# A change to a kernel

A Trainium2 kernel in raw Bass. Each change is traced through the code before it is run; then its result is given, and at the end why.

## The inputs

The reference program's inputs, by name, type and shape:

~~~text
L0_attn_hidden_states: float32 [8, 256, 256]
L0_attn_Wi: float32 [256, 256]
L0_attn_Wf: float32 [256, 256]
L0_attn_Wg: float32 [256, 256]
L0_attn_g_norm_weight: float32 [256]
L0_attn_Wo: float32 [256, 256]
L0_ffn_gate_w: float32 [8, 256]
L0_ffn_router_bias: float32 [8]
L0_ffn_W1: float32 [8, 256, 176]
L0_ffn_W3: float32 [8, 256, 176]
L0_ffn_W2: float32 [8, 176, 256]
L0_ffn_sw1: float32 [352, 256]
L0_ffn_sw3: float32 [352, 256]
L0_ffn_sw2: float32 [256, 352]
L1_attn_Wq: float32 [256, 256]
L1_attn_bq: float32 [256]
L1_attn_Wk: float32 [256, 256]
L1_attn_bk: float32 [256]
L1_attn_Wv: float32 [256, 256]
L1_attn_bv: float32 [256]
L1_attn_Wo: float32 [256, 256]
L1_attn_bo: float32 [256]
L1_ffn_gate_w: float32 [256, 16]
L1_ffn_expert_bias: float32 [16]
L1_ffn_shared_gate_w: float32 [256, 128]
L1_ffn_shared_up_w: float32 [256, 128]
L1_ffn_shared_down_w: float32 [128, 256]
L1_ffn_experts_gate_up: float32 [16, 256, 256]
L1_ffn_experts_down: float32 [16, 128, 256]
~~~

## The kernel

This version passes the check below. Parts that the changes do not touch are left out, as marked.

~~~python
import numpy as np
import concourse.bass as bass
from concourse import mybir
from contextlib import ExitStack
F32 = mybir.dt.float32
F16 = mybir.dt.float16
I32 = mybir.dt.int32
ALU = mybir.AluOpType
ACT = mybir.ActivationFunctionType
AX = mybir.AxisListType
P = 128
# ... lines 12 to 20 stand in the diff
T = B * S
NTT = T // P
GT = 4
NG = NTT // GT
# ... lines 25 to 28 left out
SCORE_SCALE = 0.5
# ... lines 30 to 34 left out
def list_chunks(m):
    full = [(0, i, min(LINE, m.FULL - i), i) for i in range(0, m.FULL, LINE)]
# ... lines 37 to 39 left out
        self.E, self.H, self.SH = experts, hidden, shared
        self.FULL = -(-((2 * T - 1) // HALF - experts) // 2)
        self.TILES = self.FULL + experts
# ... lines 43 to 46 left out
MOE0 = Moe(8, 176, 352)
MOE1 = Moe(16, 128, 128)
MAXE = 16
Q = 32
def macaron_kernel(nc, a, out):
    ctx = ExitStack()
    with ctx:
        def sb(name, shape, dt=F32):
            return ctx.enter_context(nc.sbuf_tensor(name, shape, dt))
        def sem(name):
# ... lines 57 to 63 stand in the diff
        ones16 = sb("ones16", [P, P], F16)
        before16 = sb("before16", [P, P], F16)
        iota = sb("iota", [P, P])
        tokens16 = sb("tokens16", [P, NTT], F16)
# ... lines 68 to 78 stand in the diff
        w2_at = sb("w2", [P, MOE1.E * D])
        LAYERS = {}
        for n, m in (("f0", MOE0), ("f1", MOE1)):
# ... lines 82 to 100 left out
        mv = sb("mv", [P, NTT, 2])
        sd = sb("sd", [P, NTT])
        rs = sb("rs", [P, NTT])
# ... lines 104 to 110 stand in the diff
            def __init__(self):
                self.at = 0
# ... lines 113 to 133 left out
        f_oh = [c(NTT * MAXE), c(NTT * MAXE)]
        f_m16 = c(NG, (GT + 1) * MAXE, dt=F16)
        f_pos = c(GT * MAXE)
        f_carry = [c(MAXE) for _ in range(2)]
# ... lines 138 to 148 stand in the diff
        f_cum = c(MAXE + 1)
        f_bound = c(2, MAXE + 1)
        f_own = c(MAXE)
        f_rest = c(MAXE)
        f_base = c(2, MAXE)
# ... lines 154 to 189 stand in the diff
        g_si = [c(GW) for _ in range(KD)]
        g_t1 = [c(GW) for _ in range(KD)]
        g_o = [c(GW) for _ in range(KD)]
# ... lines 193 to 199 left out
        c.at = tiles_at
# ... lines 201 to 206 left out
        mx = [c(2) for _ in range(2)]
        nm = [c(2) for _ in range(2)]
# ... lines 209 to 215 stand in the diff
        x_in = [sem(f"x_in{g}") for g in range(NG)]
        loads = {}
        order = [("const", [(ident, a["ident"]), (ones, a["ones"]), (ones16, a["ones16"]),
# ... lines 219 to 238 left out
        def load_now(eng, name):
            for dst, src in dict(order)[name]:
                full = dst[tuple(slice(None) for _ in dst.shape)]
                eng.dma_start(full, src).then_inc(loads[name][0], 16)
# ... lines 243 to 245 left out
        numbers_set = sem("numbers_set")
# ... lines 247 to 255 left out
        def count(name, total):
            if name not in made:
                made[name], left_at[name] = sem(name), 0
# ... lines 259 to 265 stand in the diff
            nd = BY_DVE[kind]
            copies = 2 * NG
            totals = dict(stats=NTT, aggr=NG, stdev=NG, rstd=NG, xn_dve=NG * nd, xn_act=NG * (GT - nd),
# ... lines 269 to 272 left out
            if kind != "h":
                totals["shift"] = totals["rstd"]
            lists = {}
            if mixes:
# ... lines 277 to 287 stand in the diff
                             y_in=[32] * (2 * NG))
            elif kind == "h":
# ... lines 290 to 303 left out
        for number, kind in enumerate(kinds):
# ... lines 305 to 320 left out
        def normalised(eng, s, g, t):
            nd = s["nd"]
            if t < nd:
# ... lines 324 to 331 stand in the diff
            held = g - HELD[s["kind"]]
            return bank[(6, 7)[half] if held < 0 or held % 2 == 0 else (2, 4)[half]]
# ... lines 334 to 344 left out
        def _(sp):
            x_dram = a["x"].rearrange("(g t p) d -> g p t d", g=NG, p=P)
            def load_x(g):
                sp.dma_start(X[:, g * GT:(g + 1) * GT, :], x_dram[g]).then_inc(x_in[g], 16)
# ... lines 349 to 361 left out
            for n, s in enumerate(stages):
                if not s["mixes"]:
                    continue
                tiles = LAYERS[s["kind"]]["m"].TILES
                E = LAYERS[s["kind"]]["m"].E
                if s["prev"] is None:
                    sp.wait_ge(*s["ends"](1))
                    _, ends = nc.values_load_multi_w_load_instructions(
                        f_end[0:1, 0:E], engines=(mybir.EngineType.SP,), min_val=0, max_val=E * SPACE - P,
                        skip_runtime_bounds_check_because="an expert has at most as many rows as there are tokens")
                    for e in range(E):
                        sp.dma_start(x_rows[bass.ds(ends[e], P), :], zeros[:, :]).then_inc(s["filled"].sem, 16)
                m = LAYERS[s["kind"]]["m"]
                rows = [{}, {}]
                def starts(which, first, n, at):
                    _, got = nc.values_load_multi_w_load_instructions(
# ... lines 378 to 382 left out
                def load_rows(j):
# ... lines 384 to 387 left out
                    if j == 0:
                        if s["prev"] is None:
                            sp.wait_ge(*s["filled"](16 * E))
# ... lines 391 to 403 stand in the diff
                    load_rows(j)
                for q in range(R):
                    sp.wait_ge(*s["y_out"][q](16 * turns(tiles, q)))
# ... lines 407 to 418 stand in the diff
            last = stages[-1]
            out_t = out.rearrange("(u t p) d -> u p t d", t=2, p=P)
            for u in range(2 * NG):
                sp.wait_ge(*last["x_new"](2 * (u + 1)))
                sp.dma_start(out_t[u], X[:, 2 * u:2 * u + 2, :]).then_inc(out_stored, 16)
            sp.wait_ge(out_stored, 16 * 2 * NG)
        @block.gpsimd
        def _(pool):
            for n in LAYERS:
                pool.memset(LAYERS[n]["router"][:, :, :], 0.0).then_inc(routers_set, 1)
            pool.memset(epsc[:, :], EPS).then_inc(eps_set, 1)
            pool.memset(zeros[:, :], 0.0).then_inc(zeros_set, 1)
# ... lines 431 to 448 left out
            for n, s in enumerate(stages):
                if not s["mixes"]:
                    continue
                tiles = LAYERS[s["kind"]]["m"].TILES
                for g in range(NG):
                    pool.wait_ge(*s["slotted"](g + 1))
                    if n == 2 and g == 0:
                        pool.wait_ge(regions_zero[0], 16 * MOE0.E)
                    if n == 3 and g == 0:
                        pool.wait_ge(regions_zero[1], 16 * (MAXE - MOE0.E))
                    for i in range(GT * g, GT * (g + 1)):
# ... lines 460 to 467 stand in the diff
                if follows and follows["kind"] == "a":
                    for b in range(B):
                        span = slice(BT * b, BT * (b + 1))
                        pool.wait_ge(*follows["xn_act"](BT * (b + 1)))
                        pool.wait_ge(*follows["exp"](2 * BT * (b + 4)))
                        pool.tensor_tensor(X[:, span, :], X[:, span, :], abo[:, :].unsqueeze(1).broadcast_to((P, BT, D)),
                                           ALU.add).then_inc(follows["bo"].sem, 1)
        @block.scalar
        def _(act):
            act.wait_ge(eps_set, 1)
            act.activation(unused[:, :], epsc[:, :], ACT.Sqrt)
            def stdev(s, g):
                act.wait_ge(*s["aggr"](g + 1))
                act.activation(sd[:, bass.ds(g * GT, GT)], mv[:, bass.ds(g * GT, GT), 1], ACT.Sqrt,
                               bias=epsc[:, :]).then_inc(s["stdev"].sem, 1)
# ... lines 483 to 489 stand in the diff
                act.wait_ge(*s["aggr"](n + 1))
                act.activation(sd[:, first:end], mv[:, first:end, 1], ACT.Sqrt, bias=epsc[:, :]).then_inc(s["stdev"].sem, 1)
# ... lines 492 to 498 stand in the diff
                at = (GT * g + 2 * h) * P
# ... lines 500 to 589 left out
            def recurrence(s):
                def first(g):
# ... lines 592 to 602 left out
                        act.activation(g_si[c], i, ACT.Sigmoid).then_inc(s["si"].sem, 1)
# ... lines 604 to 616 left out
                def second(g):
# ... lines 618 to 636 left out
            def attention(s):
# ... lines 638 to 648 left out
                def exps(b, c):
                    for h in range(2):
# ... lines 651 to 654 left out
                        for q in range(BT):
                            act.activation(pm[h][:, q, :], bank[2 + h][:, q * S:(q + 1) * S], ACT.Exp,
                                           scale=SCORE_SCALE, bias=nm[h][:, q:q + 1],
# ... lines 658 to 720 left out
        def _(pe):
# ... lines 722 to 756 left out
            def positions(s, g):
# ... lines 758 to 760 left out
                marks = f_m16[:, g, 0:(GT + 1) * E]
# ... lines 762 to 767 left out
                last.then_inc(s["pos_psum"].sem, 1)
            def mixture(s):
# ... lines 770 to 794 left out
                            last.then_inc(s["down"].sem, 1)
# ... lines 796 to 812 stand in the diff
                    if g and nk > 1:
# ... lines 814 to 835 left out
                if nk > 1:
# ... lines 837 to 840 left out
                    pe.wait_ge(*s["experts"](1))
# ... lines 842 to 852 left out
                def xT(j):
                    q = j % R
                    pe.wait_ge(*s["row_in"][q](16 * rows_due(m, j, q)))
# ... lines 856 to 862 stand in the diff
                    _, got = nc.values_load_multi_w_load_instructions(
                        f_eid[0:1, which, first:first + n], engines=(mybir.EngineType.PE,), min_val=0, max_val=E - 1,
# ... lines 865 to 881 left out
                    last.then_inc(s["r_up"].sem, 1)
# ... lines 883 to 890 stand in the diff
                        last = pe.transpose(bank[4 + q % 2][0:kp, k * P:(k + 1) * P],
                                            hh[q % 2][:, k * kp:(k + 1) * kp], ident[:, :])
                    last.then_inc(s["r_hT_psum"].sem, 1)
                def down(j):
                    q = j % R
                    pe.wait_ge(*s["r_hT"](j + 1))
                    if j >= 2:
                        pe.wait_ge(*s["r_y"](j - 1))
                    for k, kp in enumerate(m.KH):
                        for lanes, e in whose(j):
                            last = pe.matmul(bank[6 + q % 2][lanes, 0:D], hT[q % 2][0:kp, k, lanes],
# ... lines 902 to 909 stand in the diff
                            experts(*chunk)
# ... lines 911 to 1130 left out
        def _(dve):
            def constants():
                loaded(dve, "const")
                for n in LAYERS:
                    below_region(n)
                dve.tensor_scalar(region[:, :], iota[:, 0:MAXE], float(SPACE), None, ALU.mult).then_inc(numbers_set, 1)
# ... lines 1137 to 1148 stand in the diff
            def shared_add(s, g):
                for h in range(2):
                    dve.wait_ge(*s["down"](GT * g + 2 * (h + 1)))
                    for t in (2 * h, 2 * h + 1):
                        i = GT * g + t
                        dve.scalar_tensor_tensor(X[:, i, :], down_bank(s, g, h)[:, t % 2 * D:(t % 2 + 1) * D], 0.5, X[:, i, :],
                                                 ALU.mult, ALU.add).then_inc(s["shared_added"].sem, 1)
# ... lines 1156 to 1161 left out
                for u in (2 * g, 2 * g + 1):
                    combine_pair(s, u)
# ... lines 1164 to 1170 stand in the diff
                    dve.scalar_tensor_tensor(X[:, i, :], Y2[:, i, :], wts[:, 1, i:i + 1], X[:, i, :],
                                             ALU.mult, ALU.add).then_inc(s["x_new"].sem, 1)
# ... lines 1173 to 1179 left out
            def statistics(s, first, end):
                for i in range(first, end):
                    dve.bn_stats(st[:, i, :], X[:, i, :]).then_inc(s["stats"].sem, 1)
# ... lines 1183 to 1190 left out
            def unit(s, n):
                first, end = UNITS[n]
# ... lines 1193 to 1196 left out
            def unit_scales(s, n):
                span = slice(*UNITS[n])
                dve.wait_ge(*s["stdev"](n + 1))
                dve.reciprocal(rs[:, span], sd[:, span]).then_inc(s["rstd"].sem, 1)
                dve.wait_ge(*s["rstd"](n + 1))
                dve.scalar_tensor_tensor(shift[:, span], mv[:, span, 0], -1.0, rs[:, span],
                                         ALU.mult, ALU.mult).then_inc(s["shift"].sem, 1)
            def scales(s, g):
                span = slice(GT * g, GT * (g + 1))
                dve.wait_ge(*s["stdev"](g + 1))
                dve.reciprocal(rs[:, span], sd[:, span]).then_inc(s["rstd"].sem, 1)
                dve.wait_ge(*s["rstd"](g + 1))
                dve.scalar_tensor_tensor(shift[:, span], mv[:, span, 0], -1.0, rs[:, span],
# ... lines 1210 to 1216 stand in the diff
                dve.wait_ge(*s["stdev"](g + 1))
                dve.reciprocal(rs[:, span], sd[:, span]).then_inc(s["rstd"].sem, 1)
                dve.wait_ge(*s["rstd"](g + 1))
                normalise(s, g)
            def routing(s):
                L = LAYERS[s["kind"]]
                m = L["m"]
                E, nk, NT = m.E, len(m.KS), m.TILES
                steps = [0]
                def chain(ins):
                    steps[0] += 1
                    ins.then_inc(s["route"].sem, 1)
                    dve.wait_ge(*s["route"](steps[0]))
                def by_expert(ap, g=0):
                    return ap[:, g * GT * E:(g + 1) * GT * E].rearrange("p (t e) -> p t e", e=E)
# ... lines 1232 to 1238 left out
                def carry(g):
                    return f_carry[g % 2][:, 0:E] if g else region[:, 0:E]
                def choose(g, first=True, second=True):
                    span = slice(GT * g, GT * (g + 1))
                    if first:
# ... lines 1244 to 1249 left out
                        chain(dve.tensor_tensor(sel, by_expert(f_score, g),
                                                L["bias"][:, :].unsqueeze(1).broadcast_to((P, GT, E)), ALU.add))
# ... lines 1252 to 1258 stand in the diff
                        chain(dve.tensor_reduce(least, tmp, AX.X, ALU.min))
                        chain(dve.tensor_tensor(one, numbers, over_experts(least), ALU.is_equal))
                        if k == 0:
                            chain(dve.scalar_tensor_tensor(sel, one, -BIG, sel, ALU.mult, ALU.add))
                    if second:
                        dve.tensor_tensor(f_m16[:, g, 0:GT * E].rearrange("p (t e) -> p t e", e=E), by_expert(f_oh[0], g),
                                          by_expert(f_oh[1], g), ALU.add).then_inc(s["both"].sem, 1)
                def place(g):
                    span = slice(GT * g, GT * (g + 1))
                    dve.wait_ge(*s["pos_psum"](g + 1))
# ... lines 1269 to 1273 left out
                    dve.tensor_copy(slots[:, :, span], f_slotf[:, :, span]).then_inc(s["slotted"].sem, 1)
                    dve.tensor_tensor(f_carry[(g + 1) % 2][:, 0:E], carry(g), scores_bank(s, g)[:, P + GT * E:P + (GT + 1) * E],
                                      ALU.add).then_inc(s["carried"].sem, 1)
                    dve.wait_ge(*s["carried"](g + 1))
                def tile_lists():
                    if s["prev"] is None:
                        dve.tensor_copy(f_end[:, 0:E], carry(NG)).then_inc(s["ends"].sem, 1)
                    full, half = f_tilf[:, 0, 0:E], f_tilf[:, 1, 0:E]
                    own, rest, base, pick, prod = f_own[:, 0:E], f_rest[:, 0:E], f_base[:, :, 0:E], f_pick[:, :, 0:E], f_prod[:, :, 0:E]
# ... lines 1283 to 1292 left out
                    dve.tensor_scalar(f_past[:, :, 0:E + 1], f_bound[:, :, 0:E + 1], tokens[:, 0:1], None, ALU.is_lt)
                    chain(dve.scalar_tensor_tensor(base[:, 1, :], past_first[:, 0:E], 1.0 / HALF, f_bound[:, 1, 0:E], ALU.mult, ALU.subtract))
# ... lines 1295 to 1312 stand in the diff
                        chain(dve.tensor_tensor(every, oh[k], score, ALU.mult))
                        chain(dve.tensor_reduce(tall[:, k, :], every, AX.X, ALU.add))
# ... lines 1315 to 1317 left out
                    else:
                        chain(dve.tensor_scalar(f_sum, f_sum, 1e-20, None, ALU.add))
# ... lines 1320 to 1386 stand in the diff
                        kp = m.KS[c]
                        dve.wait_ge(*s["silu"](n + 1))
                        if n >= HTS:
                            dve.wait_ge(*s["down"](GT * ((n - HTS) // nk + 1)))
# ... lines 1391 to 1398 stand in the diff
                m = L["m"]
# ... lines 1400 to 1407 stand in the diff
                def finish(g):
# ... lines 1409 to 1443 left out
                tile_lists()
# ... lines 1445 to 1464 stand in the diff
                    if j >= 2:
                        dve.wait_ge(*s["r_hT_psum"](j - 1))
                    dve.tensor_tensor(hh[q % 2][:, 0:m.H], sg[q % 2][:, 0:m.H], bank[2 + q % 2][:, m.H:2 * m.H],
                                      ALU.mult).then_inc(s["r_hid"].sem, 1)
                def hidT(j):
# ... lines 1470 to 1473 left out
                    for k, kp in enumerate(m.KH):
# ... lines 1475 to 1489 stand in the diff
                    if a == m.FULL:
                        hidT(a - 1)
# ... lines 1492 to 1497 stand in the diff
                    split_pair(a)
                weights()
                shared_hidden(HELD_UP[nk], NG * nk)
# ... lines 1501 to 1507 stand in the diff
                        n = KD * g + c
                        dve.wait_ge(*s["si"](n + 1))
                        dve.tensor_tensor(g_t1[c], g_si[c], bank[2 + (3 * n + 1) % 4][:, :], ALU.mult).then_inc(s["t1"].sem, 1)
                        dve.wait_ge(*s["t1"](n + 1))
                        dve.tensor_tensor(g_t1[c], g_t1[c], g_in[c], ALU.mult).then_inc(s["t2"].sem, 1)
# ... lines 1513 to 1518 left out
                def back(g):
                    for c in range(KD):
                        n = KD * g + c
                        dve.wait_ge(*s["so"](n + 1))
                        dve.tensor_tensor(g_so[c], g_o[c], g_so[c], ALU.mult).then_inc(s["t3"].sem, 1)
# ... lines 1524 to 1528 left out
                def output_scales(half):
                    span = slice(2 * GT * half, 2 * GT * (half + 1))
# ... lines 1531 to 1556 left out
            def attention(s):
# ... lines 1558 to 1579 left out
                def weights(b, c):
# ... lines 1581 to 1636 left out
                def arrive(n):
                    first, end = UNITS[n]
# ... lines 1639 to 1676 left out
def kernel(**inputs):
# ... lines 1678 to 1682 left out
    def rows(w):
        n = -(-w.shape[0] // P)
        full = np.zeros((n * P, w.shape[1]), w.dtype)
        full[:w.shape[0]] = w
        return on_partitions(full)
    arrays = dict(constants())
    arrays["x"] = np.ascontiguousarray(v["L0_attn_hidden_states"].reshape(T, D))
    f0, f1, h, at = "L0_ffn_", "L1_ffn_", "L0_attn_", "L1_attn_"
# ... lines 1691 to 1720 left out
~~~

## The check

Each version is built for the chip and then run in the instruction-level simulator with its race detector on. The run must end, and the outputs must be finite and agree with the reference within bounds. A version can fail by a data race, a semaphore race, a deadlock, NaN or inf, wrong values, a read of memory that it has not written, or a refusal by the build. The simulator fills memory that was never written with NaN and refuses most reads of bytes that still belong to an earlier tile.

## Change 1, to the kernel above

~~~diff
--- before.py
+++ after.py
@@ -12,9 +12,10 @@
 HALF = P // 2
 D = 256
 KD = D // P
+LINE = 16
+ROW = D + LINE
+TOKEN, OWNER = D, D + 1
 R = 8
-LINE = 16
-BACK = 64
 SPACE = 2048 + P
 B, S = 8, 256
 BT = S // P
@@ -57,7 +58,7 @@
             return ctx.enter_context(nc.semaphore(name))
         X = sb("X", [P, NTT, D])
         XT = sb("XT", [P, KD, T])
-        XN = sb("XN", [P, NTT, D])
+        XN = sb("XN", [P, NTT, ROW])
         Y2 = sb("Y2", [P, NTT, D])
         ident = sb("ident", [P, P])
         ones = sb("ones", [P, P])
@@ -68,11 +69,10 @@
         tokens = sb("tokens", [P, NTT])
         lane_of = sb("lane_of", [P, 1])
         past_first = sb("past_first", [P, MAXE])
-        at_first = {n: sb(n + "_at_first", [P, m.E]) for n, m in (("f0", MOE0), ("f1", MOE1))}
         spare = sb("spare", [P, MOE1.TILES])
         below = {n: sb(n + "_below", [P, m.E]) for n, m in (("f0", MOE0), ("f1", MOE1))}
         region = sb("region", [P, MAXE])
-        zeros = sb("zeros", [P, D])
+        zeros = sb("zeros", [P, ROW])
         epsc = sb("epsc", [P, 1])
         unused = sb("unused", [P, 1])
         w13_at = sb("w13", [P, KD * MOE1.E * 2 * MOE1.H])
@@ -104,7 +104,7 @@
         shift = sb("shift", [P, NTT])
         wts = sb("wts", [P, 2, NTT])
         slots = sb("slots", [P, 2, NTT], I32)
-        closed_slots = sb("closed_slots", [P, 2, NTT], I32)
+        upper = sb("upper", [P, 1])
         ARENA = 14400
         arena = sb("arena", [P, ARENA])
         class Carve:
@@ -138,11 +138,6 @@
         f_top = c(2, NTT)
         f_sum = c(NTT)
         f_slotf = c(2, NTT)
-        f_adj = c(2, NTT)
-        f_hi = c(2, NTT, dt=I32)
-        f_lo = c(2, NTT, dt=I32)
-        f_hif = c(2, NTT)
-        f_lof = c(2, NTT)
         f_cnt = c(MAXE, dt=I32)
         f_til = c(2, MAXE, dt=I32)
         f_tilf = c(2, MAXE)
@@ -154,36 +149,30 @@
         f_past = c(2, MAXE + 1)
         f_pick = c(2, MAXE)
         f_prod = c(2, MAXE)
-        f_list = c(4)
-        f_edge = c(MAXE, 3)
-        f_level = c(3 * MAXE + 1)
-        f_rise = c(3 * MAXE)
+        f_sums = c(2)
+        f_ends = c(1)
+        f_list = c(3)
+        f_diag = c(3, HALF)
+        f_spread = c(2, HALF)
+        f_fixed = c(2, MAXE)
+        f_lane = c(2, 48)
+        f_off = c(48)
+        f_mine = c(4)
+        f_dest = c(4)
         f_eid = c(2, 48, dt=I32)
         f_start = c(2, 48, dt=I32)
         f_end = c(MAXE, dt=I32)
         tiles_at = c.at
-        xs = [c(D) for _ in range(R)]
+        xs = c(R, ROW)
         xsT = [c(KD, P) for _ in range(2)]
         sg = [c(176) for _ in range(2)]
         hh = [c(176) for _ in range(2)]
         hT = [c(2, P) for _ in range(2)]
-        f_wide = arena[:, c.at:c.at + 2 * NTT * 3 * MAXE]
         ys = [c(D) for _ in range(R)]
-        f_map = c(2, 48)
-        f_full = c(48)
-        f_empty = c(48)
-        f_second = c(48)
         f_rows = c(48, dt=I32)
         f_sg = [c(GW) for _ in range(2)]
         HTS = 9
         f_HT = c(HTS, GW)
-        marked = Y2[:, :, :].rearrange("p t d -> p (t d)").bitcast(F16)
-        f_lo16, f_hi16, f_tok16 = [], [], []
-        at = 0
-        for k in range(2):
-            for made_of, w in ((f_lo16, P), (f_hi16, 48), (f_tok16, 48)):
-                made_of.append(marked[:, at:at + NTT * w].rearrange("p (t w) -> p t w", t=NTT))
-                at += NTT * w
         c = Carve()
         g_keep = [c(GW) for _ in range(KD)]
         g_in = [c(GW) for _ in range(KD)]
@@ -209,7 +198,7 @@
         sm = [c(2) for _ in range(2)]
         ri = [c(2) for _ in range(2)]
         bank = [ctx.enter_context(nc.psum_tensor(f"bank{i}", [P, 512], F32)) for i in range(8)]
-        x_rows = nc.dram_tensor("slot_rows", (MAXE * SPACE, D), F32, kind="Internal").ap()
+        x_rows = nc.dram_tensor("slot_rows", (MAXE * SPACE, ROW), F32, kind="Internal").ap()
         y_slots = nc.dram_tensor("result_slots", (MOE1.TILES * P, D), F32, kind="Internal").ap()
         y_rows = {n: nc.dram_tensor(n + "_result_rows", (2 * T + L["m"].TILES * P, D), F32, kind="Internal").ap()
                   for n, L in LAYERS.items()}
@@ -259,7 +248,7 @@
             got = Count(made[name], left_at[name])
             left_at[name] += total
             return got
-        ROUTE_STEPS = 113
+        ROUTE_STEPS = 101
         BY_DVE = {"f0": 2, "f1": 0, "h": GT, "a": 0}
         UNITS = [(0, 2), (2, 4), (4, 6), (6, 8), (8, 12), (12, 16)]
         def stage(number, kind, prev):
@@ -277,11 +266,11 @@
                 m = LAYERS[kind]["m"]
                 nk, tiles = len(m.KS), m.TILES
                 totals |= dict(combined1=NTT, slotted=NG, rows_out=16 * 2 * NTT, rl_psum=NG, rl_copied=NG, lg_psum=NG, scored=NG,
-                               route=ROUTE_STEPS, both=NG, carried=NG, pos_psum=NG, listed=1, list_psum=1, experts=1, starts=1, closed=1,
+                               route=ROUTE_STEPS + 3 * (tiles // 4), both=NG, carried=NG, pos_psum=NG, listed=1, list_psum=1, experts=1, starts=1,
                                up=NG * nk, silu=NG * nk, hid=NG * nk, down=NTT, shared_added=NTT)
                 if prev is None:
                     totals |= dict(ends=1, filled=16 * m.E)
-                totals |= dict(marks=2, map_psum=1, map_copied=1, rows=1)
+                totals |= dict(dest=tiles // 4)
                 totals |= {k: tiles for k in ("r_xT_psum", "r_xT", "r_up", "r_silu", "r_hid", "r_hT_psum",
                                               "r_hT", "r_down", "r_y")}
                 lists = dict(row_in=[16 * rows_due(m, tiles - 1, q) for q in range(R)], y_out=[16 * turns(tiles, q) for q in range(R)],
@@ -324,8 +313,6 @@
                 eng.wait_ge(*s["xn_dve"](nd * g + t + 1))
             else:
                 eng.wait_ge(*s["xn_act"]((GT - nd) * g + t - nd + 1))
-        MAP_STEP = 5
-        map_bank = bank[4 + (MAP_STEP - 1) % 2]
         HELD = {"f0": 2, "f1": 0}
         HELD_UP = {len(MOE0.KS): 11, len(MOE1.KS): NG}
         def down_bank(s, g, half):
@@ -391,13 +378,15 @@
                         sp.wait_ge(*s["rows_out"](16 * 2 * NTT))
                     if j >= R:
                         sp.wait_ge(*s["r_xT_psum"](j - R + 1))
+                        if j % 4 == 0:
+                            sp.wait_ge(*s["dest"]((j - R) // 4 + 1))
                     if j < m.FULL:
-                        sp.dma_start(xs[q], x_rows[bass.ds(rows[0][j], P), :]).then_inc(s["row_in"][q].sem, 16)
+                        sp.dma_start(xs[:, q, :], x_rows[bass.ds(rows[0][j], P), :]).then_inc(s["row_in"][q].sem, 16)
                     else:
                         e = j - m.FULL
-                        sp.dma_start(xs[q][HALF:P, :], x_rows[e * SPACE:e * SPACE + HALF, :]
+                        sp.dma_start(xs[HALF:P, q, :], x_rows[e * SPACE:e * SPACE + HALF, :]
                                      ).then_inc(s["row_in"][q].sem, 16)
-                        sp.dma_start(xs[q][0:HALF, :], x_rows[bass.ds(rows[1][e], HALF), :]
+                        sp.dma_start(xs[0:HALF, q, :], x_rows[bass.ds(rows[1][e], HALF), :]
                                      ).then_inc(s["row_in"][q].sem, 16)
                 sp.wait_ge(*s["starts"](1))
                 for j in range(tiles):
@@ -407,12 +396,12 @@
                 first = y_rows[s["kind"]][0:T, :].rearrange("(u t p) d -> u p t d", t=2, p=P)
                 second = y_rows[s["kind"]][T:2 * T, :].rearrange("(u t p) d -> u p t d", t=2, p=P)
                 for u in range(2 * NG):
-                    sp.dma_start(XN[:, 2 * u:2 * u + 2, :], first[u]).then_inc(s["y_in"][u].sem, 16)
+                    sp.dma_start(XN[:, 2 * u:2 * u + 2, 0:D], first[u]).then_inc(s["y_in"][u].sem, 16)
                     sp.dma_start(Y2[:, 2 * u:2 * u + 2, :], second[u]).then_inc(s["y_in"][u].sem, 16)
                 if s["prev"] is None:
                     for e in range(MAXE):
                         sp.dma_start(x_rows[e * SPACE:(e + 1) * SPACE, :].rearrange("(t p) d -> p t d", p=P),
-                                     zeros[:, :].unsqueeze(1).broadcast_to((P, SPACE // P, D))
+                                     zeros[:, :].unsqueeze(1).broadcast_to((P, SPACE // P, ROW))
                                      ).then_inc(regions_zero[e // MOE0.E], 16)
                 if s["kind"] == "f0" and stages[n + 1]["kind"] == "f1":
                     load_now(sp, "f1_experts")
@@ -460,8 +449,9 @@
                         in_turn(s, g, i - GT * g)
                         for k in range(2):
                             scatter(x_rows, slots[:, k, i:i + 1], XN[:, i, :], s["rows_out"])
-                pool.wait_ge(*s["rows"](1))
                 for j in range(tiles):
+                    if j % 4 == 0:
+                        pool.wait_ge(*s["dest"](j // 4 + 1))
                     pool.wait_ge(*s["r_y"](j + 1))
                     scatter(y_rows[s["kind"]], f_rows[:, j:j + 1], ys[j % R], s["y_out"][j % R])
                 follows = stages[n + 1] if n + 1 < len(stages) else None
@@ -483,7 +473,7 @@
             def normalise(s, g):
                 act.wait_ge(*s["shift"](g + 1))
                 for i in range(GT * g + s["nd"], GT * (g + 1)):
-                    act.activation(XN[:, i, :], X[:, i, :], ACT.Identity, scale=rs[:, i:i + 1],
+                    act.activation(XN[:, i, 0:D], X[:, i, :], ACT.Identity, scale=rs[:, i:i + 1],
                                    bias=shift[:, i:i + 1]).then_inc(s["xn_act"].sem, 1)
             def unit_stdev(s, n):
                 first, end = UNITS[n]
@@ -492,7 +482,7 @@
             def unit_normalise(s, n):
                 act.wait_ge(*s["shift"](n + 1))
                 for i in range(*UNITS[n]):
-                    act.activation(XN[:, i, :], X[:, i, :], ACT.Identity, scale=rs[:, i:i + 1],
+                    act.activation(XN[:, i, 0:D], X[:, i, :], ACT.Identity, scale=rs[:, i:i + 1],
                                    bias=shift[:, i:i + 1]).then_inc(s["xn_act"].sem, 1)
             def copy_pair(s, g, h, b):
                 act.wait_ge(*s["xT_psum"](2 * g + h + 1))
@@ -796,17 +786,9 @@
                 def tile_lists():
                     pe.wait_ge(*s["listed"](1))
                     placed(s, NG)
-                    for k in range(4):
-                        last = pe.transpose(bank[7][0:1, k * P:(k + 1) * P], f_list[:, k:k + 1], ident[:, :])
+                    last = pe.matmul(bank[7][:, 0:3 * HALF], ones[:, :], f_diag[:, :, :].rearrange("p c j -> p (c j)"),
+                                     start=True, stop=True)
                     last.then_inc(s["list_psum"].sem, 1)
-                def slot_tokens():
-                    pe.wait_ge(*s["marks"](2))
-                    pe.wait_ge(*s["r_hT"](MAP_STEP - 2))
-                    for k in range(2):
-                        for i in range(NTT):
-                            last = pe.matmul(map_bank[:, 2 * P + k * m.TILES:2 * P + (k + 1) * m.TILES], f_lo16[k][:, i, :],
-                                             f_tok16[k][:, i, 0:m.TILES], start=(i == 0), stop=(i == NTT - 1))
-                    last.then_inc(s["map_psum"].sem, 1)
                 for g in range(EARLY if early(s) else 0, NG):
                     if not (early(s) and g == EARLY):
                         transpose_pairs(s, g, (0, 1))
@@ -856,7 +838,7 @@
                     if j >= 2:
                         pe.wait_ge(*s["r_xT"](j - 1))
                     for k in range(KD):
-                        last = pe.transpose(bank[q % 2][:, k * P:(k + 1) * P], xs[q][:, k * P:(k + 1) * P], ident[:, :])
+                        last = pe.transpose(bank[q % 2][:, k * P:(k + 1) * P], xs[:, q, k * P:(k + 1) * P], ident[:, :])
                     last.then_inc(s["r_xT_psum"].sem, 1)
                 chosen = [{}, {}]
                 def experts(which, first, n, at):
@@ -883,8 +865,6 @@
                 def hid(j):
                     q = j % R
                     pe.wait_ge(*s["r_hid"](j + 1))
-                    if j == MAP_STEP - 1:
-                        pe.wait_ge(*s["map_copied"](1))
                     if j >= 2:
                         pe.wait_ge(*s["r_hT"](j - 1))
                     for k, kp in enumerate(m.KH):
@@ -902,8 +882,6 @@
                                              L["w2"][k][:, e, :], start=(k == 0), stop=(k == len(m.KH) - 1))
                     last.then_inc(s["r_down"].sem, 1)
                 def full_tile(j):
-                    if j == MAP_STEP:
-                        slot_tokens()
                     up(j)
                     for chunk in list_chunks(m):
                         if chunk[3] and chunk[3] == j + 3:
@@ -1137,12 +1115,12 @@
                 dve.tensor_copy(tokens[:, :], tokens16[:, :]).then_inc(numbers_set, 1)
                 dve.wait_ge(numbers_set, 2 + len(LAYERS))
                 dve.tensor_scalar(lane_of[:, :], tokens[:, 0:1], 1.0, None, ALU.subtract).then_inc(numbers_set, 1)
+                dve.tensor_scalar(upper[:, :], tokens[:, 0:1], float(HALF), None, ALU.is_gt).then_inc(numbers_set, 1)
                 dve.tensor_scalar(past_first[:, :], region[:, :], float(HALF), None, ALU.add).then_inc(numbers_set, 1)
-                for n in LAYERS:
-                    m = LAYERS[n]["m"]
-                    dve.tensor_scalar(at_first[n][:, :], iota[:, 0:m.E], float(P - SPACE), float(P * (m.FULL - BACK) + HALF),
-                                      ALU.mult, ALU.add).then_inc(numbers_set, 1)
-                dve.wait_ge(numbers_set, 4 + 2 * len(LAYERS))
+                dve.memset(XN[:, :, D:ROW], 0.0).then_inc(numbers_set, 1)
+                dve.wait_ge(numbers_set, 6 + len(LAYERS))
+                dve.tensor_scalar(XN[:, :, TOKEN], tokens[:, :], float(T), None, ALU.add).then_inc(numbers_set, 1)
+                dve.wait_ge(numbers_set, 7 + len(LAYERS))
             def below_region(n):
                 E = LAYERS[n]["m"].E
                 dve.tensor_scalar(below[n][:, :], iota[:, 0:E], float(E), None, ALU.subtract).then_inc(numbers_set, 1)
@@ -1164,7 +1142,7 @@
             def combine_pair(s, u):
                 dve.wait_ge(*s["y_in"][u](32))
                 for i in (2 * u, 2 * u + 1):
-                    dve.scalar_tensor_tensor(X[:, i, :], XN[:, i, :], wts[:, 0, i:i + 1], X[:, i, :],
+                    dve.scalar_tensor_tensor(X[:, i, :], XN[:, i, 0:D], wts[:, 0, i:i + 1], X[:, i, :],
                                              ALU.mult, ALU.add).then_inc(s["combined1"].sem, 1)
                 for i in (2 * u, 2 * u + 1):
                     dve.wait_ge(*s["combined1"](i + 1))
@@ -1210,7 +1188,7 @@
                                          ALU.mult, ALU.mult).then_inc(s["shift"].sem, 1)
             def normalise(s, g):
                 for i in range(GT * g, GT * g + s["nd"]):
-                    dve.tensor_scalar(XN[:, i, :], X[:, i, :], mv[:, i, 0:1], rs[:, i:i + 1],
+                    dve.tensor_scalar(XN[:, i, 0:D], X[:, i, :], mv[:, i, 0:1], rs[:, i:i + 1],
                                       ALU.subtract, ALU.mult).then_inc(s["xn_dve"].sem, 1)
             def scale_all(s, g):
                 span = slice(GT * g, GT * (g + 1))
@@ -1252,7 +1230,8 @@
                     for k in range(2):
                         if not (first, second)[k]:
                             continue
-                        top, least, one = f_top[:, k, span], f_sum[:, span], by_expert(f_oh[k], g)
+                        least = f_sum[:, span] if k else XN[:, span, OWNER]
+                        top, one = f_top[:, k, span], by_expert(f_oh[k], g)
                         chain(dve.tensor_reduce(top, sel, AX.X, ALU.max))
                         chain(dve.tensor_tensor(tmp, sel, over_experts(top), ALU.is_equal))
                         chain(dve.tensor_tensor(tmp, tmp, numbers, ALU.mult))
@@ -1295,18 +1274,47 @@
                     dve.tensor_tensor(pick, f_past[:, :, 0:E], f_past[:, :, 1:E + 1], ALU.subtract)
                     chain(dve.scalar_tensor_tensor(base[:, 1, :], own, 2.0, base[:, 1, :], ALU.mult, ALU.add))
                     chain(dve.scalar_tensor_tensor(prod, base, lane_of[:, 0:1], pick, ALU.add, ALU.mult))
-                    chain(dve.tensor_reduce(f_list[:, 0:2], prod, AX.X, ALU.add))
+                    chain(dve.tensor_reduce(f_sums, prod, AX.X, ALU.add))
+                    dve.scalar_tensor_tensor(f_list[:, 0:1], f_sums[:, 0:1], 2.0, f_sums[:, 1:2], ALU.mult, ALU.add)
                     chain(dve.tensor_tensor(prod, pick, iota[:, 0:E].unsqueeze(1).broadcast_to((P, 2, E)), ALU.mult))
-                    dve.tensor_reduce(f_list[:, 2:4], prod, AX.X, ALU.add).then_inc(s["listed"].sem, 1)
+                    chain(dve.tensor_reduce(f_list[:, 1:2], prod, AX.XY, ALU.add))
+                    chain(dve.tensor_tensor(prod, pick, carry(NG).unsqueeze(1).broadcast_to((P, 2, E)), ALU.mult))
+                    chain(dve.tensor_reduce(f_ends, prod, AX.XY, ALU.add))
+                    chain(dve.scalar_tensor_tensor(f_list[:, 2:3], f_list[:, 0:1], -float(HALF), f_ends, ALU.mult, ALU.add))
+                    dve.tensor_tensor(f_diag, ident[:, 0:HALF].unsqueeze(1).broadcast_to((P, 3, HALF)),
+                                      f_list[:, :].unsqueeze(2).broadcast_to((P, 3, HALF)), ALU.mult).then_inc(s["listed"].sem, 1)
+                lists = bank[7][:, 0:3 * HALF].rearrange("p (c j) -> p c j", c=3)
+                spans = ((0, m.FULL), (2 * m.FULL, 2 * m.FULL + E))
                 def copy_lists():
                     dve.wait_ge(*s["list_psum"](1))
-                    spans = ((m.FULL, 0), (E, P + 2 * m.FULL))
-                    for k, (n, at) in enumerate(spans):
-                        last = dve.tensor_scalar(f_start[0:1, k, 0:n], bank[7][0:1, at:at + n], float((P, HALF)[k]), None, ALU.mult)
+                    for k, (at, end) in enumerate(spans):
+                        last = dve.tensor_scalar(f_start[0:1, k, 0:end - at], lists[0:1, 0, at:end], float(HALF), None, ALU.mult)
                     last.then_inc(s["starts"].sem, 1)
-                    for k, (n, at) in enumerate(spans):
-                        last = dve.tensor_copy(f_eid[0:1, k, 0:n], bank[7][0:1, 2 * P + at:2 * P + at + n])
+                    dve.tensor_copy(f_spread[:, :, :], lists[:, 1:3, :])
+                    for k, (at, end) in enumerate(spans):
+                        last = dve.tensor_copy(f_eid[0:1, k, 0:end - at], lists[0:1, 1, at:end])
                     last.then_inc(s["experts"].sem, 1)
+                def lanes():
+                    (_, full), (at, end) = spans
+                    dve.wait_ge(*s["experts"](1))
+                    fixed, split = f_fixed[:, :, 0:E], f_lane[:, :, m.FULL:NT]
+                    dve.tensor_copy(fixed[:, 0, :], iota[:, 0:E])
+                    dve.tensor_tensor(fixed[:, 1, :], carry(NG), region[:, 0:E], ALU.subtract)
+                    chain(dve.tensor_copy(f_lane[:, :, 0:full], f_spread[:, :, 0:full]))
+                    chain(dve.tensor_scalar(fixed[:, 1, :], fixed[:, 1, :], float(HALF), float(HALF), ALU.min, ALU.add))
+                    chain(dve.tensor_tensor(fixed, fixed, f_spread[:, :, at:end], ALU.subtract))
+                    chain(dve.scalar_tensor_tensor(split, fixed, upper[:, 0:1], f_spread[:, :, at:end], ALU.mult, ALU.add))
+                    dve.tensor_scalar(f_lane[:, 0, 0:NT], f_lane[:, 0, 0:NT], float(-E), None, ALU.add)
+                    chain(dve.tensor_scalar(f_lane[:, 1, 0:NT], f_lane[:, 1, 0:NT], lane_of[:, 0:1], None, ALU.is_gt))
+                    chain(dve.scalar_tensor_tensor(f_off[:, 0:NT], f_lane[:, 1, 0:NT], 0.0, spare[:, 0:NT], ALU.is_equal, ALU.mult))
+                def dest(b):
+                    js, qs = slice(4 * b, 4 * (b + 1)), slice(4 * (b % 2), 4 * (b % 2 + 1))
+                    dve.wait_ge(*s["r_xT_psum"](4 * (b + 1)))
+                    chain(dve.tensor_tensor(f_mine, xs[:, qs, OWNER], f_lane[:, 0, js], ALU.is_equal))
+                    chain(dve.scalar_tensor_tensor(f_dest, f_mine, float(-T), xs[:, qs, TOKEN], ALU.mult, ALU.add))
+                    chain(dve.tensor_tensor(f_dest, f_dest, f_lane[:, 1, js], ALU.mult))
+                    dve.scalar_tensor_tensor(f_rows[:, js], f_dest, -1.0, f_off[:, js], ALU.add, ALU.add).then_inc(s["dest"].sem, 1)
+                    dve.wait_ge(*s["dest"](b + 1))
                 def weights():
                     tall = f_top
                     for k in range(2):
@@ -1320,67 +1328,6 @@
                     chain(dve.reciprocal(f_sum, f_sum))
                     for k in range(2):
                         chain(dve.scalar_tensor_tensor(wts[:, k, :], tall[:, k, :], 0.5, f_sum, ALU.mult, ALU.mult))
-                def close_slots():
-                    flat = "p a b -> p (a b)"
-                    si, adj = closed_slots[:, :, :].rearrange(flat), f_adj.rearrange(flat)
-                    edge, level = f_edge[:, 0:E, :], f_level[:, 1:3 * E + 1].rearrange("p (e k) -> p e k", k=3)
-                    wide = f_wide[:, 0:2 * NTT * 3 * E].rearrange("p (i b) -> p i b", b=3 * E)
-                    def over_slots(ap):
-                        return ap.unsqueeze(1).broadcast_to((P, 2 * NTT, 3 * E))
-                    dve.memset(f_level[:, 0:1], 0.0)
-                    dve.tensor_copy(edge[:, :, 0], region[:, 0:E])
-                    dve.tensor_copy(edge[:, :, 1], past_first[:, 0:E])
-                    dve.tensor_copy(level[:, :, 0], at_first[s["kind"]][:, :])
-                    dve.scalar_tensor_tensor(level[:, :, 1], f_bound[:, 0, 0:E], float(P), past_first[:, 0:E], ALU.mult, ALU.subtract)
-                    chain(dve.scalar_tensor_tensor(edge[:, :, 2], f_own[:, 0:E], float(P), past_first[:, 0:E], ALU.mult, ALU.add))
-                    dve.tensor_tensor(wide, f_slotf.rearrange(flat).unsqueeze(2).broadcast_to((P, 2 * NTT, 3 * E)),
-                                      over_slots(f_edge[:, 0:E, :].rearrange("p e k -> p (e k)")), ALU.is_ge)
-                    chain(dve.scalar_tensor_tensor(level[:, :, 2], f_bound[:, 1, 0:E], float(HALF), edge[:, :, 2], ALU.mult, ALU.subtract))
-                    chain(dve.tensor_tensor(f_rise[:, 0:3 * E], f_level[:, 1:3 * E + 1], f_level[:, 0:3 * E], ALU.subtract))
-                    chain(dve.tensor_tensor(wide, wide, over_slots(f_rise[:, 0:3 * E]), ALU.mult))
-                    chain(dve.tensor_reduce(adj, wide, AX.X, ALU.add))
-                    chain(dve.tensor_tensor(adj, adj, f_slotf.rearrange(flat), ALU.add))
-                    chain(dve.tensor_copy(si, adj))
-                    chain(dve.tensor_scalar(f_hi.rearrange(flat), si, 6, None, ALU.arith_shift_right))
-                    chain(dve.tensor_scalar(f_hif.rearrange(flat), f_hi.rearrange(flat), float(-2 * m.FULL), 0.0, ALU.add, ALU.max))
-                    dve.scalar_tensor_tensor(si, f_hif.rearrange(flat), float(HALF), adj, ALU.mult, ALU.add
-                                             ).then_inc(s["closed"].sem, 1)
-                    dve.wait_ge(*s["closed"](1))
-                def split_slots():
-                    flat = "p a b -> p (a b)"
-                    si = closed_slots[:, :, :].rearrange(flat)
-                    chain(dve.tensor_scalar(f_hi.rearrange(flat), si, 7, BACK - 1, ALU.arith_shift_right, ALU.bitwise_and))
-                    chain(dve.tensor_scalar(f_lo.rearrange(flat), si, P - 1, None, ALU.bitwise_and))
-                    chain(dve.tensor_copy(f_hif.rearrange(flat), f_hi.rearrange(flat)))
-                    chain(dve.tensor_copy(f_lof.rearrange(flat), f_lo.rearrange(flat)))
-                def mark(k, first, end):
-                    n = end - first
-                    numbers_hi = f_hif[:, k, first:end].unsqueeze(2).broadcast_to((P, n, NT))
-                    numbers_lo = f_lof[:, k, first:end].unsqueeze(2).broadcast_to((P, n, P))
-                    hi = f_hi16[k][:, first:end, 0:NT]
-                    steps[0] += 1
-                    dve.tensor_tensor(hi, iota[:, 0:NT].unsqueeze(1).broadcast_to((P, n, NT)), numbers_hi,
-                                      ALU.is_equal).then_inc(s["route"].sem, 1)
-                    dve.tensor_tensor(f_lo16[k][:, first:end, :], iota[:, :].unsqueeze(1).broadcast_to((P, n, P)), numbers_lo,
-                                      ALU.is_equal)
-                    dve.wait_ge(*s["route"](steps[0]))
-                    last = dve.tensor_tensor(f_tok16[k][:, first:end, 0:NT], hi,
-                                             tokens16[:, first:end].unsqueeze(2).broadcast_to((P, n, NT)), ALU.mult)
-                    if end == NTT:
-                        last.then_inc(s["marks"].sem, 1)
-                def copy_map():
-                    dve.wait_ge(*s["map_psum"](1))
-                    dve.tensor_copy(f_map[:, :, 0:NT], map_bank[:, 2 * P:2 * P + 2 * NT].rearrange("p (k j) -> p k j", k=2)
-                                    ).then_inc(s["map_copied"].sem, 1)
-                def rows():
-                    dve.wait_ge(*s["map_copied"](1))
-                    both = f_map[:, :, 0:NT]
-                    full, empty, second = f_full[:, 0:NT], f_empty[:, 0:NT], f_second[:, 0:NT]
-                    chain(dve.tensor_tensor(full, both[:, 0, :], both[:, 1, :], ALU.add))
-                    chain(dve.scalar_tensor_tensor(empty, full, 0.0, spare[:, 0:NT], ALU.is_equal, ALU.mult))
-                    chain(dve.tensor_scalar(second, both[:, 1, :], 0.0, float(T), ALU.is_gt, ALU.mult))
-                    chain(dve.scalar_tensor_tensor(full, full, -1.0, second, ALU.add, ALU.add))
-                    dve.tensor_tensor(f_rows[:, 0:NT], full, empty, ALU.add).then_inc(s["rows"].sem, 1)
                 def shared_hidden(first, end):
                     for n in range(first, end):
                         g, c = n // nk, n % nk
@@ -1391,8 +1338,7 @@
                         dve.tensor_tensor(f_HT[0:kp, n % HTS, :], f_sg[n % 2][0:kp, :], bank[4 + n % 2][0:kp, :],
                                           ALU.mult).then_inc(s["hid"].sem, 1)
                 return dict(steps=steps, choose=choose, place=place, tile_lists=tile_lists, copy_lists=copy_lists,
-                            weights=weights, close_slots=close_slots, split_slots=split_slots, mark=mark,
-                            copy_map=copy_map, rows=rows, shared_hidden=shared_hidden)
+                            weights=weights, lanes=lanes, dest=dest, shared_hidden=shared_hidden)
             ahead = {}
             def mixture(s):
                 L = LAYERS[s["kind"]]
@@ -1400,8 +1346,7 @@
                 nk, NT = len(m.KS), m.TILES
                 r = ahead["routing"] if early(s) else routing(s)
                 steps, choose, place, tile_lists, copy_lists = (r[k] for k in ("steps", "choose", "place", "tile_lists", "copy_lists"))
-                weights, close_slots, split_slots, mark = (r[k] for k in ("weights", "close_slots", "split_slots", "mark"))
-                copy_map, rows, shared_hidden = (r[k] for k in ("copy_map", "rows", "shared_hidden"))
+                weights, lanes, dest, shared_hidden = (r[k] for k in ("weights", "lanes", "dest", "shared_hidden"))
                 def arrive(g):
                     taken(s, g)
                     moments(s, g)
@@ -1445,20 +1390,15 @@
                 if nk > 1:
                     shared_hidden(2 * NG, 2 * NG + 1)
                     copy_lists()
-                    close_slots()
-                    split_slots()
+                    lanes()
                     shared_add(s, 0)
                     shared_hidden(2 * NG + 1, 2 * NG + 3)
                     shared_add(s, 1)
                 else:
-                    shared_hidden(0, 1)
-                    close_slots()
-                    split_slots()
-                    shared_hidden(1, 2)
+                    shared_hidden(0, 2)
                     copy_lists()
+                    lanes()
                     shared_hidden(2, NG)
-                dve.wait_ge(*s["rows_out"](16 * 2 * NTT))
-                mark(0, 0, NTT)
                 def hid(j):
                     q = j % R
                     dve.wait_ge(*s["r_silu"](j + 1))
@@ -1475,15 +1415,11 @@
                         last = dve.tensor_copy(hT[q % 2][0:kp, k, :], bank[4 + q % 2][0:kp, k * P:(k + 1) * P])
                     last.then_inc(s["r_hT"].sem, 1)
                 def full_tile(j):
-                    if j == MAP_STEP:
-                        copy_map()
                     if j >= 1:
                         hidT(j - 1)
                     hid(j)
-                    if j < 4:
-                        mark(1, 4 * j, 4 * (j + 1))
-                    if j == MAP_STEP:
-                        rows()
+                    if j % 4 == 1:
+                        dest(j // 4)
                 def split_pair(a):
                     b = a + 1
                     hid(a)
@@ -1492,6 +1428,8 @@
                     hid(b)
                     hidT(a)
                     hidT(b)
+                    if b % 4 == 1 and b + 2 < NT:
+                        dest(b // 4)
                 for j in range(m.FULL):
                     full_tile(j)
                 for a in range(m.FULL, m.TILES, 2):
@@ -1501,7 +1439,7 @@
                 if s["next"] is None or s["next"]["kind"] != "h":
                     for g in range(HELD[s["kind"]], NG - 1):
                         shared_add(s, g)
-                assert steps[0] == ROUTE_STEPS, steps
+                assert steps[0] == ROUTE_STEPS + 3 * (NT // 4), steps
             def recurrence(s):
                 def front(g):
                     for c in range(KD):
~~~

### Trace

1. Hunks, in order.
- Constants: `ROW = D + LINE` = 272, `TOKEN, OWNER` = 256, 257; `BACK` goes.
- `XN` becomes [P, 16, 272] and `zeros` [P, 272]; `at_first` and `closed_slots` go; `upper` is new.
- Arena: `f_adj` to `f_lof`, the edge, level and map arrays, `f_wide` and the Y2 marks go; `f_sums` to `f_dest` come; `xs` is `c(R, ROW)`.
- `x_rows` widens; ROUTE_STEPS 113 to 101; `closed`, `marks`, `map_*`, `rows` give way to `dest`.
- SP: waits on `dest`, wide row loads, `XN[..., 0:D]` for results. Pool: waits on `dest` per four tiles. ACT: writes `0:D`.
- PE: one fp32 matmul into bank 7 replaces four transposes; `slot_tokens` and its waits go.
- DVE: constants, OWNER in `choose`, new `tile_lists`, `copy_lists`, `lanes`, `dest`; the closing, splitting, marking and map work goes.

2. Space. With each piece rounded up to `LINE` floats, the arena loses 160 + 176 + 240 = 576 floats and gains 576 + 128 = 704, a growth of 128 floats inside fixed ARENA. The printed arrays from `xs` to `f_HT` take 2176+512+352+352+512+2048+48+1024+4608 = 11632, leaving 2768 before `tiles_at`. Printed lists there come to about 1970; the omitted carve lines hold the rest. Outside, `XN` adds 1024 B and `zeros` 64 B, against 96 and 128 B saved. No full sum can be formed.

3. Constants. Is the wait count right? After `2 + L`, four increments follow (lane_of, upper, past_first, memset), giving `6 + len(LAYERS)`; the TOKEN write gives 7 + L. TOKEN is written only after the memset is waited for. ACT writes bytes 0:D of each row, DVE columns 256 to 271, so they are disjoint.

4. Tile counts. MOE0: FULL = ceil(55/2) = 28, TILES = 36. MOE1: FULL = ceil(47/2) = 24, TILES = 40. `2*FULL+E` is 64 in both, exactly the `HALF` columns of `f_diag`, so no list entry is cut off.

5. Chain count. Removed: close_slots 9, split_slots 4, mark 1+4, rows 4, total 22. Added: the changed lines of tile_lists go from 2 to 6, lanes 6, total 10. 113 − 12 = 101, and each `dest` has 3 chains. The assertion holds if dest runs NT//4 times. MOE0: j = 1, 5, ..., 25 gives batches 0..6, and b = 29, 33 give 7, 8: nine. MOE1: j = 1..21 gives 0..5, and b = 25, 29, 33, 37 give 6..9: ten. `b + 2 < NT` holds at 33 (35 < 36) and 37 (39 < 40).

6. Lists. `f_list` column 0 is 2*sums0 + sums1, in units of 64 rows. Could both sums be non-zero for one partition? Fulls occupy at most FULL entries; the old code read the second list from 2*FULL, and the printed pick is zero before its first bound and after its last. The bound initialisation is left out, but the change does not alter it. Starts multiply by HALF, matching the old P times sums0. Column 2 is end − 64·start, the rows remaining; an unused entry gives 0.

7. Dependencies there. `f_list[:, 0:1]` has no increment, yet the next DVE instruction is chained and column 2 is computed four instructions later. The reduces over `AX.XY` give [P,1]. The multiply into `f_diag` follows the chain on column 2. PE waits `listed`, and ones.T @ diag puts each value on every partition; the values are small integers. N = 192 fits bank 7.

8. Bank 7 now has all four quadrants written for certain. Can that meet another reader? The transposes already covered all 512 columns on partition 0, and `placed(s, NG)` still precedes. DVE reads lists for `f_start`, `f_spread` and `f_eid`; the `experts` increment is on the last read, and PE has `pe.wait_ge(*s["experts"](1))`. The DVE queue is strict FIFO, which the Trainium skill's VectorE page qualifies: issue order alone does not make a same-engine read-after-write safe. `lanes` begins with `dve.wait_ge(*s["experts"](1))`, after `f_spread` and one later copy.

9. `lanes` numbers. Upper is p+1 > 64, so p ≥ 64. Split upper half: expert e, limit 64 + min(count, 64). Lower half: the spread expert and remaining count. Full tiles: the spread. `f_lane[0]` subtracts E; OWNER is the minimum over `iota − E`, also e − E. Equality therefore matches. Each dependent step is chained, with the unchained ones followed by a chained neighbour.

10. `dest` values. TOKEN = id + 1 + T. First choice: subtract T, giving id; second choice: id + T, after the −1. An invalid lane gives 0 − 1 + spare, as before. The lane test makes stale rows harmless unless they are NaN. First stage: the fill writes 128 full-width rows after each end, `zeros[:, :]` being ROW wide. An unused tile reads rows 0..127 of region 0, inside count + 128. A last half tile also ends within the fill. Later regions are zeroed at ROW width.

11. OWNER timing. `choose` writes it with a chain before `place` increments `slotted`, and Pool waits `slotted` before scattering. Does the removed DVE wait on `rows_out` leave next-stage writes of XN or `slots` free? SP waits `rows_out` at j = 0, then issues `y_in` later in its order; `combine_pair` waits `y_in` 32. That closes both.

12. `xs` reuse. dest(0) waits r_xT_psum 4, which follows PE's `row_in` waits for tiles 0..3, so their DMAs have landed. SP tile 8 overwrites slot 0 after dest ≥ 1; tiles 9..11 follow on SP. Tile 12 waits 2, tile 32 waits 7 (batch 6, at j = 25 or b = 25), tile 36 waits 8 (batch 7, at b = 29). Scratch and `f_rows` are guarded by three chains and `dest(b + 1)`.

13. Deadlock? At DVE j = 1, hidT(0) and hid(1) precede dest(0), which needs the transpose of tile 3. PE's transpose needs row loads and `r_xT(2)`. The printed DVE tile functions do not copy it, so another engine presumably does. The PE order around `xT` in `full_tile` is left out; a look-ahead of two tiles would reach tile 3 before needing hidT(1). At j = 25 tile 27 is needed; at b = 33 tile 35, after hidT(32) and hidT(33) are done. SP can load tiles 0..7 without any dest, and tile 12 needs only batch 1 from j = 5. Pool's scatter for tile 0 waits dest(0), and `ys` is not reused until tile 8. No cycle appears in printed lines.

14. Removed PE waits (`marks`, `map_copied`) protected only the map columns of bank 4; `hid` writes under P·k columns remain guarded by `r_hT(j - 1)`. The Y2 marks are gone, so `y_in` into Y2 has fewer competitors.

15. Weighing. No certain fault is found. Residual risks are the hidden PE transpose look-ahead (deadlock), arena space, and hidden uses of XN as a flat array. The riskiest new access is DVE's read of `xs[:, qs, OWNER]` against SP's reload, closed by `sp.wait_ge(*s["dest"]((j - R) // 4 + 1))`. The forecast is a pass.

Verdict before the run: it passes the check (chance of passing: 82 in 100).

### Result

The version passed the check. It also gave the right result on a Trainium2 chip.

## Why change 1 passed

A near version failed with a data race:

~~~text
PsumBankConflict: PSUM bank conflict (core 0): PE WRITE(bank7) and the earlier DVE READ(bank7) both use PSUM bank 7, partitions 0-31, and nothing orders them: the earlier instruction is DVE instruction #180 and engine PE is only synchronized with DVE instructions through #177.
Prior Instruction I-12485 : DVE TensorCopy out=[dt.float32@arena_set+2224:[[14400, 128], [48, 2], [1, 28]]] in=[dt.float32@bank7_set+64:[[512, 128], [64, 2], [1, 28]]]  update:S[route]++1
[cut]
~~~

From that version to this one:

~~~diff
--- before.py
+++ after.py
@@ -154,4 +154,5 @@
         f_list = c(3)
         f_diag = c(3, HALF)
+        f_spread = c(2, HALF)
         f_fixed = c(2, MAXE)
         f_lane = c(2, 48)
@@ -1290,4 +1291,5 @@
                         last = dve.tensor_scalar(f_start[0:1, k, 0:end - at], lists[0:1, 0, at:end], float(HALF), None, ALU.mult)
                     last.then_inc(s["starts"].sem, 1)
+                    dve.tensor_copy(f_spread[:, :, :], lists[:, 1:3, :])
                     for k, (at, end) in enumerate(spans):
                         last = dve.tensor_copy(f_eid[0:1, k, 0:end - at], lists[0:1, 1, at:end])
@@ -1295,11 +1297,12 @@
                 def lanes():
                     (_, full), (at, end) = spans
+                    dve.wait_ge(*s["experts"](1))
                     fixed, split = f_fixed[:, :, 0:E], f_lane[:, :, m.FULL:NT]
                     dve.tensor_copy(fixed[:, 0, :], iota[:, 0:E])
                     dve.tensor_tensor(fixed[:, 1, :], carry(NG), region[:, 0:E], ALU.subtract)
-                    chain(dve.tensor_copy(f_lane[:, :, 0:full], lists[:, 1:3, 0:full]))
+                    chain(dve.tensor_copy(f_lane[:, :, 0:full], f_spread[:, :, 0:full]))
                     chain(dve.tensor_scalar(fixed[:, 1, :], fixed[:, 1, :], float(HALF), float(HALF), ALU.min, ALU.add))
-                    chain(dve.tensor_tensor(fixed, fixed, lists[:, 1:3, at:end], ALU.subtract))
-                    chain(dve.scalar_tensor_tensor(split, fixed, upper[:, 0:1], lists[:, 1:3, at:end], ALU.mult, ALU.add))
+                    chain(dve.tensor_tensor(fixed, fixed, f_spread[:, :, at:end], ALU.subtract))
+                    chain(dve.scalar_tensor_tensor(split, fixed, upper[:, 0:1], f_spread[:, :, at:end], ALU.mult, ALU.add))
                     dve.tensor_scalar(f_lane[:, 0, 0:NT], f_lane[:, 0, 0:NT], float(-E), None, ALU.add)
                     chain(dve.tensor_scalar(f_lane[:, 1, 0:NT], f_lane[:, 1, 0:NT], lane_of[:, 0:1], None, ALU.is_gt))
~~~

The easiest place to break was bank 7. The new matmul puts the lists in `bank[7][:, 0:3 * HALF]`, and every lane needs them, while PE may go on once `pe.wait_ge(*s["experts"](1))` passes. The line that keeps this right is `dve.tensor_copy(f_spread[:, :, :], lists[:, 1:3, :])`. It stands ahead of the `f_eid` copies, the last of which carries the `experts` increment, so every DVE read of the lists is issued before that release. `lanes` then reads only SBUF, after `dve.wait_ge(*s["experts"](1))`.

The near version lacked the copy. Its `chain(dve.tensor_copy(f_lane[:, :, 0:full], lists[:, 1:3, 0:full]))` read bank 7 after the release. The message names that read: offset 64, two rows of 28, updating `route`, with 28 being MOE0's FULL. It was DVE #180, while PE was synchronised only through #177. #177 is likely the last `f_eid` copy, with two `fixed` instructions between. The PE write is not printed. Two later reads of `lists` in the near `lanes` stood equally unprotected.

The message supplies the conflict rule. The Trainium skill's PSUM page likewise requires two engines on one bank and quadrant to be kept apart. The near version on a chip: not run.

The trace in hindsight. The forecast was right. Step 8 decided it: the `experts` increment is on the last bank 7 read. Step 15 nevertheless called the `xs` reload the riskiest access and did not list bank 7 among the risks.

False: step 3, "ACT writes bytes 0:D of each row"; `0:D` counts fp32 columns, so ACT writes columns 0 to 255. The conclusion that the ranges are disjoint stands. Step 7, "computed four instructions later"; column 2 is the fifth instruction after column 0. Step 8, "one later copy"; two `f_eid` copies follow `f_spread`. Step 14, the waits "protected only the map columns of bank 4"; `marks` guarded PE's reads of `f_lo16` and `f_tok16` in Y2.

Step 13's look-ahead was a guess about left-out PE lines; the pass shows no deadlock there. Step 2's open space sum is settled by the build. Steps 6 and 13 to 15 leaned on unseen lines.

To carry over. When a change makes later code need values from a PSUM bank, check that each read of that bank precedes the increment on which PE waits before reusing it; copy the values to SBUF before that increment if they are needed later.
